# Residual FFN with common and per-sequence expert low-rank adapters

A Trainium2 kernel in raw Bass, and a series of changes to it. Each change is traced through the code, then its result is given.

Each of four steps handles two sequences: the up projection with its adapters, a ReLU, the down projection with its adapters, and the residual add. Operands are split into a rounded part and a remainder (`HI`, `LO`), and three of the four cross products are accumulated in PSUM. PE runs the matmuls; ACT rounds operands and evacuates PSUM; DVE forms remainders and adds the residual; GpSimd prepares the expert adapters; SP, with ACT for the first weights, issues the DMAs. Four `bank_h` and two `bank_o` banks serve the up and down tiles, `bank_low` the input adapter and `bank_t` the folded common weights and the transposes. Hand-written semaphore counts, which grow with `step`, order every buffer's refill behind its last reader.

## The reference

~~~python
import numpy as np
import jax
import jax.numpy as jnp
def _softmax(x, axis=-1):
    return jax.nn.softmax(x, axis=axis)
def _gelu(x):
    return jax.nn.gelu(x, approximate=True)
def _silu(x):
    return jax.nn.silu(x)
def _sigmoid(x):
    return jax.nn.sigmoid(x)
def _layernorm(x, axis=-1, eps=1e-05):
    m = jnp.mean(x, axis=axis, keepdims=True)
    v = jnp.var(x, axis=axis, keepdims=True)
    return (x - m) / jnp.sqrt(v + eps)
def _scatter_add(tgt, idx, src, axis=0):
    return tgt.at[idx].add(src)
def _segment_sum(src, seg, n):
    return jax.ops.segment_sum(src, seg, n)
kernel_name = 'mk_cond_resid_d1_seqx_r4_6250b3'
def setup_inputs(seed: int=0):
    np.random.seed(seed)
    _w = jnp.asarray
    def _rec_inputs():
        import jax
        import jax.numpy as jnp
        _rk = jax.random.key(seed)
        x = -0.0003929 + 0.9999 * jax.random.normal(jax.random.fold_in(_rk, 1), (8, 256, 256), jnp.float32)
        _lenS = 256 - jax.random.randint(jax.random.fold_in(_rk, 7), (8,), 0, max(1, 256 // 4) + 1, jnp.int32)
        _lenS2 = 256 - jax.random.randint(jax.random.fold_in(_rk, 8), (8,), 0, max(1, 256 // 4) + 1, jnp.int32)
        itok_B_0_7 = jax.random.randint(jax.random.fold_in(_rk, 11), (8,), 0, 8, jnp.int32)
        return (x, itok_B_0_7)
    x, itok_B_0_7 = _rec_inputs()
    def _L0_cond_setup():
        import jax, jax.numpy as jnp
        import numpy as np
        B, S, D, F = (32, 128, 256, 1024)
        R_COMMON, R_DOMAIN, E = (16, 16, 8)
        ALPHA = 2.0
        def _expert_lora(x, expert_ids, Wa, Wb):
            Ab = Wa[expert_ids]
            Bb = Wb[expert_ids]
            low = jnp.einsum('bsd,brd->bsr', x, Ab)
            return ALPHA * jnp.einsum('bsr,bor->bso', low, Bb)
        key = jax.random.key(seed)
        ks = jax.random.split(key, 12)
        sd = lambda k, shape: jax.random.normal(k, shape, dtype=jnp.float32) * (1.0 / np.sqrt(shape[-1]))
        return {'hidden_states': jax.random.normal(ks[0], (B, S, D), dtype=jnp.float32), 'expert_ids': jax.random.randint(ks[1], (B,), 0, E, dtype=jnp.int32), 'wi': sd(ks[2], (F, D)), 'wo': sd(ks[3], (D, F)), 'common_wi_a': sd(ks[4], (R_COMMON, D)), 'common_wi_b': sd(ks[5], (F, R_COMMON)), 'common_wo_a': sd(ks[6], (R_COMMON, F)), 'common_wo_b': sd(ks[7], (D, R_COMMON)), 'experts_wi_a': sd(ks[8], (E, R_DOMAIN, D)), 'experts_wi_b': sd(ks[9], (F, R_DOMAIN)) * jnp.ones((E, 1, 1)) * 0.0 + sd(ks[9], (E, F, R_DOMAIN)), 'experts_wo_a': sd(ks[10], (E, R_DOMAIN, F)), 'experts_wo_b': sd(ks[11], (E, D, R_DOMAIN))}
    _L0_cond_all = _L0_cond_setup()
    _L0_cond_in = {k: v for k, v in _L0_cond_all.items() if k in ('wi', 'wo', 'common_wi_a', 'common_wi_b', 'common_wo_a', 'common_wo_b', 'experts_wi_a', 'experts_wi_b', 'experts_wo_a', 'experts_wo_b')}
    del _L0_cond_all
    return {'x': x, 'itok_B_0_7': itok_B_0_7, 'L0_cond_wi': _L0_cond_in['wi'], 'L0_cond_wo': _L0_cond_in['wo'], 'L0_cond_common_wi_a': _L0_cond_in['common_wi_a'], 'L0_cond_common_wi_b': _L0_cond_in['common_wi_b'], 'L0_cond_common_wo_a': _L0_cond_in['common_wo_a'], 'L0_cond_common_wo_b': _L0_cond_in['common_wo_b'], 'L0_cond_experts_wi_a': _L0_cond_in['experts_wi_a'], 'L0_cond_experts_wi_b': _L0_cond_in['experts_wi_b'], 'L0_cond_experts_wo_a': _L0_cond_in['experts_wo_a'], 'L0_cond_experts_wo_b': _L0_cond_in['experts_wo_b']}
def reference(x, itok_B_0_7, L0_cond_wi, L0_cond_wo, L0_cond_common_wi_a, L0_cond_common_wi_b, L0_cond_common_wo_a, L0_cond_common_wo_b, L0_cond_experts_wi_a, L0_cond_experts_wi_b, L0_cond_experts_wo_a, L0_cond_experts_wo_b):
    import jax
    import jax.numpy as jnp
    def _L0_cond_ref(hidden_states, expert_ids, wi, wo, common_wi_a, common_wi_b, common_wo_a, common_wo_b, experts_wi_a, experts_wi_b, experts_wo_a, experts_wo_b):
        import jax, jax.numpy as jnp
        import numpy as np
        B, S, D, F = (32, 128, 256, 1024)
        R_COMMON, R_DOMAIN, E = (16, 16, 8)
        ALPHA = 2.0
        def _expert_lora(x, expert_ids, Wa, Wb):
            Ab = Wa[expert_ids]
            Bb = Wb[expert_ids]
            low = jnp.einsum('bsd,brd->bsr', x, Ab)
            return ALPHA * jnp.einsum('bsr,bor->bso', low, Bb)
        x = hidden_states
        hidden_i = jnp.einsum('bsd,fd->bsf', x, wi)
        hidden_i += ALPHA * jnp.einsum('bsr,fr->bsf', jnp.einsum('bsd,rd->bsr', x, common_wi_a), common_wi_b)
        hidden_i += _expert_lora(x, expert_ids, experts_wi_a, experts_wi_b)
        hidden_i = jax.nn.relu(hidden_i)
        hidden_o = jnp.einsum('bsf,df->bsd', hidden_i, wo)
        hidden_o += ALPHA * jnp.einsum('bsr,dr->bsd', jnp.einsum('bsf,rf->bsr', hidden_i, common_wo_a), common_wo_b)
        hidden_o += _expert_lora(hidden_i, expert_ids, experts_wo_a, experts_wo_b)
        return hidden_o
    x = x + _L0_cond_ref(x, itok_B_0_7, L0_cond_wi, L0_cond_wo, L0_cond_common_wi_a, L0_cond_common_wi_b, L0_cond_common_wo_a, L0_cond_common_wo_b, L0_cond_experts_wi_a, L0_cond_experts_wi_b, L0_cond_experts_wo_a, L0_cond_experts_wo_b)
    return x
_drawn_inputs = setup_inputs
def setup_inputs(seed=0):
    import zlib
    import numpy as np
    out = dict(_drawn_inputs(seed))
    spreads = {}
    factors = {}
    for name, (base, spread) in spreads.items():
        noise = np.random.default_rng([zlib.crc32(name.encode()), seed]).standard_normal(out[name].shape)
        drawn = base * np.exp(spread * noise) if base else spread * noise
        out[name] = jnp.asarray(drawn.astype(out[name].dtype))
    for name, factor in factors.items():
        out[name] = (out[name] * factor).astype(out[name].dtype)
    return out
~~~

## The kernel

This version passes the check below.

~~~python
from contextlib import ExitStack
import concourse.bass as bass
from concourse import mybir
F32 = mybir.dt.float32
F32R = mybir.dt.float32r
I32 = mybir.dt.int32
ALU = mybir.AluOpType
ACT = mybir.ActivationFunctionType
HI, LO = 0, 1
ALPHA = 2.0
def conditional_ffn(nc, xt, xn, ids, wit, wot, rec_p, rec_bi, bic, rec_bo, aoc, boc, out):
    P = 128
    STEPS, _, KD, T = xt.shape
    TT, D = xn.shape[2:]
    MF = wit.shape[1]
    F = MF * P
    E, BLK, _ = rec_bi.shape
    R = BLK // 2
    PAIR = 2
    S = T // PAIR
    B = STEPS * PAIR
    SEQ_TILES = TT // PAIR
    WIN = D + R
    WC = R + D + R
    AI = KD * 3 * BLK
    KF = 3 * BLK
    KB = 3 * R
    BANK = 512
    WARM_UP = 6
    NG = MF // 2
    assert T == BANK and KD * P == D and 4 * BLK == P
    WIN_AT, OUT_AT, RANK_AT, AO_AT = [0, R], [R, 0], [0, D], [0, R + D]
    COMMON_ROWS, EXPERT_ROWS = [(0, 1), (3, 5), (7, 8)], [(1, 3), (5, 7)]
    B_LO, LOW_REST = slice(0, BLK), slice(BLK, 2 * BLK)
    BO_LO, TL_REST = slice(0, R), slice(2 * R, 3 * R)
    PIECES = [(0, 1), (1, 2), (2, 4), (4, 6), (6, 8)]
    PIECE_OF = [0, 1, 2, 2, 3, 3, 4, 4]
    PIECE_LOAD = [0, 0, 1, 2, 2]
    with ExitStack() as ctx:
        def sb(name, shape, dt=F32):
            return ctx.enter_context(nc.sbuf_tensor(name, shape, dt))
        def sem(name):
            return ctx.enter_context(nc.semaphore(name))
        bank_h = [ctx.enter_context(nc.psum_tensor(f"bank_h{i}", [P, BANK], F32)) for i in range(4)]
        bank_o = [ctx.enter_context(nc.psum_tensor(f"bank_o{i}", [P, BANK], F32)) for i in range(2)]
        bank_low = ctx.enter_context(nc.psum_tensor("bank_low", [P, BANK], F32))
        bank_t = ctx.enter_context(nc.psum_tensor("bank_t", [P, BANK], F32))
        out_bank = [bank_o[0], bank_o[1], bank_h[0], bank_h[1]]
        def up_bank(step, m):
            if step == 0 and m >= 4:
                return bank_o[m - 4] if m < 6 else bank_h[m - 4]
            return bank_h[(m + 2) % 4]
        ident = sb("ident", [P, P])
        zeros = sb("zeros", [P, P])
        act_warm = sb("act_warm", [P, 1])
        idt = sb("idt", [1, B], I32)
        x_raw = sb("x_raw", [P, KD, T])
        x_res = sb("x_res", [P, 2, TT, D])
        wi_raw = sb("wi_raw", [P, MF, KD, P])
        wo_raw = sb("wo_raw", [P, MF, D])
        p_raw = sb("p_raw", [P, PAIR, AI + MF * R])
        bi_raw = sb("bi_raw", [P, PAIR, F])
        bo_raw = sb("bo_raw", [KB, PAIR, D])
        aoc_raw = sb("aoc_raw", [KB, F])
        boc_raw = sb("boc_raw", [KB, D])
        xT = [sb(f"xT{s}", [P, KD, T], F32R) for s in (HI, LO)]
        wiT = [sb(f"wiT{s}", [P, MF, KD, P], F32R) for s in (HI, LO)]
        wcat = [sb(f"wcat{s}", [P, MF, WC], F32R) for s in (HI, LO)]
        ai_stack = sb("ai_stack", [P, PAIR, KD, P], F32R)
        bi_stack = [sb(f"bi_stack{i}", [P, PAIR, F], F32R) for i in range(2)]
        bo_stack = sb("bo_stack", [KF, PAIR, D], F32R)
        aoc_stack = sb("aoc_stack", [P, F], F32R)
        boc_stack = sb("boc_stack", [P, D], F32R)
        low_stack = sb("low_stack", [P, T], F32R)
        hid = [sb(f"hid{s}", [P, MF, T], F32R) for s in (HI, LO)]
        lo_sb = [sb(f"lo_sb{i}", [P, KF // R, R]) for i in range(2)]
        lo_stack = [sb(f"lo_stack{i}", [KF, P], F32R) for i in range(2)]
        o_sb = sb("o_sb", [P, TT, D])
        ids_in, x_in, res_in = sem("ids_in"), [sem(f"x_in{k}") for k in range(KD)], sem("res_in")
        wi_in = [sem(f"wi_in{i}") for i in range(3)]
        wo_in, aoc_in, boc_in = sem("wo_in"), sem("aoc_in"), sem("boc_in")
        common_in = sem("common_in")
        p_in, bi_in = [sem(f"p_in{b}") for b in range(PAIR)], [sem(f"bi_in{b}") for b in range(PAIR)]
        bo_in = sem("bo_in")
        zeros_ready, ident_zero, ident_ready = sem("zeros_ready"), sem("ident_zero"), sem("ident_ready")
        pad_ready, bo_zero = sem("pad_ready"), sem("bo_zero")
        x_hi, x_lo = sem("x_hi"), sem("x_lo")
        wi0_hi, wi_hi, wi_lo = sem("wi0_hi"), sem("wi_hi"), sem("wi_lo")
        ai_hi, ai_ready = sem("ai_hi"), sem("ai_ready")
        bi_hi, bi_ready, bo_hi, bo_ready = sem("bi_hi"), sem("bi_ready"), sem("bo_hi"), sem("bo_ready")
        aoc_hi, aoc_lo, boc_hi, boc_lo = sem("aoc_hi"), sem("aoc_lo"), sem("boc_hi"), sem("boc_lo")
        prod_done, wo_sum, wo_hi, wo_lo = sem("prod_done"), sem("wo_sum"), sem("wo_hi"), sem("wo_lo")
        ao_hi, ao_ready = sem("ao_hi"), [sem(f"ao_ready{b}") for b in range(PAIR)]
        low_done, low_hi, low_lo = sem("low_done"), sem("low_hi"), sem("low_lo")
        up_done, hid_hi, hid_lo = sem("up_done"), sem("hid_hi"), sem("hid_lo")
        main_done, lo_copied = sem("main_done"), sem("lo_copied")
        tl_done, tl_hi, tl_lo = sem("tl_done"), sem("tl_hi"), sem("tl_lo")
        fin_done, added, stored = sem("fin_done"), sem("added"), sem("stored")
        def ai_part(b):
            return p_raw[:, b, 0:AI].rearrange("p (k c) -> p k c", k=KD)
        def rank_rows(span):
            return slice(span[0] * R, span[1] * R)
        def ao_part(b):
            return p_raw[:, b, AI:].rearrange("p (m r) -> p m r", r=R)
        block = ctx.enter_context(nc.Block())
        @block.sync
        def _(sp):
            def load_x(step):
                if step:
                    sp.wait_ge(x_lo, step * KD)
                for k in range(KD):
                    sp.dma_start(x_raw[:, k, :], xt[step, :, k, :]).then_inc(x_in[k], 16)
            def load_res(step):
                if step >= 2:
                    sp.wait_ge(added, (step - 1) * TT)
                sp.dma_start(x_res[:, step % 2, :, :], xn[step]).then_inc(res_in, 16)
            def experts(step):
                return [sp.value_load(idt[0:1, step * PAIR + b:step * PAIR + b + 1], min_val=0, max_val=E - 1)
                        for b in range(PAIR)]
            def gather_bi(step, e, b):
                if step:
                    sp.wait_ge(bi_ready, step * PAIR)
                for span in EXPERT_ROWS:
                    sp.dma_start(bi_raw[rank_rows(span), b, :], rec_bi[bass.ds(e, 1), :, :].rearrange("o r f -> (o r) f")
                                 ).then_inc(bi_in[b], 16)
            def gather_bo(step, e, b):
                if step:
                    sp.wait_ge(bo_ready, step)
                sp.dma_start(bo_raw[:, b, :], rec_bo[bass.ds(e, 1), :, :].rearrange("o r d -> (o r) d")).then_inc(bo_in, 16)
            def gather_p(step, e, b):
                if step:
                    sp.wait_ge(ao_ready[b], step)
                sp.dma_start(p_raw[:, b, :], rec_p[bass.ds(e, 1), :, :].rearrange("o p n -> (o p) n")).then_inc(p_in[b], 16)
            def store(step, t):
                sp.wait_ge(added, step * TT + t + 1)
                sp.dma_start(out[step, :, t, :], o_sb[:, t, :]).then_inc(stored, 16)
            sp.dma_start(idt[:, :], ids.rearrange("(o n) -> o n", o=1)).then_inc(ids_in, 16)
            load_x(0)
            sp.wait_ge(ids_in, 16)
            first = experts(0)
            for b in range(PAIR):
                gather_p(0, first[b], b)
            for b in range(PAIR):
                gather_bi(0, first[b], b)
            for span in COMMON_ROWS:
                n = span[1] - span[0]
                sp.dma_start(bi_raw[rank_rows(span), :, :], bic[0:n * R, :].unsqueeze(1).broadcast_to([n * R, PAIR, F])
                             ).then_inc(common_in, 16)
            sp.dma_start(wi_raw[:, 4:, :, :], wit[:, 4:, :, :]).then_inc(wi_in[2], 16)
            sp.dma_start(aoc_raw[:, :], aoc).then_inc(aoc_in, 16)
            sp.dma_start(boc_raw[:, :], boc).then_inc(boc_in, 16)
            sp.dma_start(wo_raw[:, :, :], wot).then_inc(wo_in, 16)
            for b in range(PAIR):
                gather_bo(0, first[b], b)
            load_res(0)
            for step in range(STEPS):
                if step + 1 < STEPS:
                    load_x(step + 1)
                    load_res(step + 1)
                    e = experts(step + 1)
                    for b in range(PAIR):
                        gather_bi(step + 1, e[b], b)
                    for b in range(PAIR):
                        gather_p(step + 1, e[b], b)
                    for b in range(PAIR):
                        gather_bo(step + 1, e[b], b)
                for t in range(TT):
                    store(step, t)
            sp.wait_ge(stored, STEPS * TT * 16)
        @block.gpsimd
        def _(pool):
            def stack_ai(step):
                for b in range(PAIR):
                    pool.wait_ge(p_in[b], (step + 1) * 16)
                    if step:
                        pool.wait_ge(low_done, step)
                        pool.wait_ge(bo_ready, step)
                    nc.gpsimd.tensor_copy(ai_stack[:, b, :, 0:3 * BLK], ai_part(b)).then_inc(ai_hi, 1)
                for b in range(PAIR):
                    pool.wait_ge(ai_hi, step * PAIR + b + 1)
                    nc.gpsimd.tensor_tensor(ai_stack[:, b, :, 3 * BLK:], ai_part(b)[:, :, BLK:2 * BLK],
                                            ai_stack[:, b, :, BLK:2 * BLK].bitcast(F32), ALU.subtract).then_inc(ai_ready, 1)
            def stack_bi_hi(step):
                for b in range(PAIR):
                    if step == 0:
                        pool.wait_ge(common_in, len(COMMON_ROWS) * 16)
                    if step >= 2:
                        pool.wait_ge(up_done, (step - 1) * MF)
                    pool.wait_ge(bi_in[b], (step + 1) * len(EXPERT_ROWS) * 16)
                    nc.gpsimd.tensor_copy(bi_stack[step % 2][:, b, :], bi_raw[:, b, :]).then_inc(bi_hi, 1)
            def stack_bi_rest(step):
                for b in range(PAIR):
                    pool.wait_ge(bi_hi, (step + 1) * PAIR)
                    rows = bi_stack[step % 2][B_LO, b, :]
                    nc.gpsimd.tensor_tensor(rows, bi_raw[B_LO, b, :], rows.bitcast(F32), ALU.subtract).then_inc(bi_ready, 1)
            def stack_bo(step):
                if step:
                    pool.wait_ge(fin_done, step * TT)
                pool.wait_ge(bo_in, (step + 1) * PAIR * 16)
                pool.wait_ge(ao_ready[PAIR - 1], step + 1)
                nc.gpsimd.tensor_copy(bo_stack[0:KB, :, :], bo_raw[:, :, :]).then_inc(bo_hi, 1)
                pool.wait_ge(bo_hi, step + 1)
                rows = bo_stack[BO_LO, :, :]
                nc.gpsimd.tensor_tensor(rows, bo_raw[BO_LO, :, :], rows.bitcast(F32), ALU.subtract).then_inc(bo_ready, 1)
            def place_ao(step, b):
                if step:
                    pool.wait_ge(main_done, (step - 1) * TT + (b + 1) * SEQ_TILES)
                    pool.wait_ge(bi_ready, (step + 1) * PAIR)
                cols = slice(AO_AT[b], AO_AT[b] + R)
                nc.gpsimd.tensor_copy(wcat[HI][:, :, cols], ao_part(b)).then_inc(ao_hi, 1)
                pool.wait_ge(ao_hi, step * PAIR + b + 1)
                nc.gpsimd.tensor_tensor(wcat[LO][:, :, cols], ao_part(b), wcat[HI][:, :, cols].bitcast(F32),
                                        ALU.subtract).then_inc(ao_ready[b], 1)
            nc.gpsimd.memset(ident[:, :], 0.0).then_inc(ident_zero, 1)
            pool.wait_ge(ident_zero, 1)
            nc.gpsimd.affine_select(out=ident[:, :], in_=ident[:, :], compare_op=ALU.not_equal, fill=1.0, base=0,
                                    pattern=[[-1, P]], channel_multiplier=1).then_inc(ident_ready, 1)
            nc.gpsimd.memset(boc_stack[:, :].bitcast(F32), 0.0).then_inc(pad_ready, 1)
            nc.gpsimd.memset(aoc_stack[:, :].bitcast(F32), 0.0).then_inc(pad_ready, 1)
            nc.gpsimd.memset(bo_stack[:, :, :].bitcast(F32), 0.0).then_inc(bo_zero, 1)
            stack_ai(0)
            stack_bi_hi(0)
            pool.wait_ge(aoc_hi, 1)
            pool.wait_ge(bi_hi, PAIR)
            rows = aoc_stack[TL_REST, :]
            nc.gpsimd.tensor_tensor(rows, aoc_raw[TL_REST, :], rows.bitcast(F32), ALU.subtract).then_inc(aoc_lo, 1)
            pool.wait_ge(aoc_lo, 1)
            for i in range(NG):
                pool.wait_ge(wo_hi, i + 1)
                to = [wcat[s][:, 2 * i:2 * i + 2, R:R + D] for s in (HI, LO)]
                nc.gpsimd.tensor_tensor(to[LO], wo_raw[:, 2 * i:2 * i + 2, :], to[HI].bitcast(F32),
                                        ALU.subtract).then_inc(wo_lo, 1)
            for b in range(PAIR):
                place_ao(0, b)
            pool.wait_ge(bo_zero, 1)
            stack_bo(0)
            for step in range(1, STEPS):
                stack_ai(step)
                stack_bi_hi(step)
                stack_bi_rest(step)
                for b in range(PAIR):
                    place_ao(step, b)
                stack_bo(step)
        @block.scalar
        def _(act):
            act.dma_start(wi_raw[:, 0:2, :, :], wit[:, 0:2, :, :]).then_inc(wi_in[0], 16)
            act.dma_start(wi_raw[:, 2:4, :, :], wit[:, 2:4, :, :]).then_inc(wi_in[1], 16)
            act.wait_ge(zeros_ready, 1)
            nc.scalar.copy(act_warm[:, :], zeros[:, 0:1])
            def split_x(step):
                for k in range(KD):
                    act.wait_ge(x_in[k], (step + 1) * 16)
                    if step:
                        act.wait_ge(up_done, step * MF)
                    nc.scalar.copy(xT[HI][:, k, :], x_raw[:, k, :]).then_inc(x_hi, 1)
            def split_wi(i):
                a, z = PIECES[i]
                act.wait_ge(wi_in[PIECE_LOAD[i]], 16)
                nc.scalar.copy(wiT[HI][:, a:z, :, :], wi_raw[:, a:z, :, :]).then_inc(wi_hi, 1)
            def split_wo(i):
                act.wait_ge(wo_sum, i + 1)
                nc.scalar.copy(wcat[HI][:, 2 * i:2 * i + 2, R:R + D], wo_raw[:, 2 * i:2 * i + 2, :]).then_inc(wo_hi, 1)
            def low_part(step):
                act.wait_ge(low_done, step + 1)
                nc.scalar.mul(low_stack[:, :], bank_low[:, :], ALPHA).then_inc(low_hi, 1)
            def hidden(step, m):
                act.wait_ge(up_done, step * MF + m + 1)
                nc.scalar.activation(hid[HI][:, m, :], up_bank(step, m)[:, :], ACT.Relu).then_inc(hid_hi, 1)
            def low_copy(step, t):
                act.wait_ge(main_done, step * TT + t + 1)
                at = RANK_AT[t // SEQ_TILES]
                ranks = out_bank[t][:, at:at + R]
                nc.scalar.copy(lo_sb[t % 2][:, :, :], ranks.unsqueeze(1).broadcast_to([P, KF // R, R])).then_inc(lo_copied, 1)
            def turned(step, t):
                act.wait_ge(tl_done, step * TT + t + 1)
                nc.scalar.mul(lo_stack[t % 2][:, :], bank_t[0:KF, t * P:(t + 1) * P], ALPHA).then_inc(tl_hi, 1)
            split_x(0)
            for i in range(1, len(PIECES)):
                split_wi(i)
            act.wait_ge(aoc_in, 16)
            act.wait_ge(pad_ready, 2)
            nc.scalar.copy(aoc_stack[0:KB, :], aoc_raw[:, :]).then_inc(aoc_hi, 1)
            act.wait_ge(boc_in, 16)
            nc.scalar.mul(boc_stack[0:KB, :], boc_raw[:, :], ALPHA).then_inc(boc_hi, 1)
            low_part(0)
            hidden(0, 0)
            hidden(0, 1)
            split_wo(0)
            split_wo(1)
            hidden(0, 2)
            hidden(0, 3)
            hidden(0, 4)
            hidden(0, 5)
            split_wo(2)
            split_wo(3)
            hidden(0, 6)
            hidden(0, 7)
            for step in range(STEPS):
                more = step + 1 < STEPS
                if step:
                    for m in range(MF):
                        hidden(step, m)
                if more:
                    split_x(step + 1)
                for t in range(TT - 1):
                    low_copy(step, t)
                    turned(step, t)
                low_copy(step, TT - 1)
                if more:
                    low_part(step + 1)
                turned(step, TT - 1)
        @block.vector
        def _(dve):
            def rest(to, src, scale, hi):
                op = ALU.max if scale is None else ALU.mult
                return nc.vector.scalar_tensor_tensor(out=to, in0=src, scalar=0.0 if scale is None else scale,
                                                      in1=hi.bitcast(F32), op0=op, op1=ALU.subtract)
            def rest_x(step, k):
                dve.wait_ge(x_hi, step * KD + k + 1)
                nc.vector.tensor_tensor(xT[LO][:, k, :], x_raw[:, k, :], xT[HI][:, k, :].bitcast(F32),
                                        ALU.subtract).then_inc(x_lo, 1)
            def rest_wi(i):
                a, z = PIECES[i]
                if i:
                    dve.wait_ge(wi_hi, i)
                else:
                    dve.wait_ge(wi0_hi, 1)
                nc.vector.tensor_tensor(wiT[LO][:, a:z, :, :], wi_raw[:, a:z, :, :], wiT[HI][:, a:z, :, :].bitcast(F32),
                                        ALU.subtract).then_inc(wi_lo, 1)
            def rest_bi(b):
                dve.wait_ge(bi_hi, b + 1)
                rows = bi_stack[0][B_LO, b, :]
                nc.vector.tensor_tensor(rows, bi_raw[B_LO, b, :], rows.bitcast(F32), ALU.subtract).then_inc(bi_ready, 1)
            def rest_low(step):
                dve.wait_ge(low_hi, step + 1)
                rows = low_stack[LOW_REST, :]
                rest(rows, bank_low[LOW_REST, :], ALPHA, rows).then_inc(low_lo, 1)
            def hidden_rest(step, m):
                dve.wait_ge(hid_hi, step * MF + m + 1)
                rest(hid[LO][:, m, :], up_bank(step, m)[:, :], None, hid[HI][:, m, :]).then_inc(hid_lo, 1)
            def wo_add(i):
                dve.wait_ge(prod_done, i + 1)
                dve.wait_ge(wo_in, 16)
                rows = wo_raw[:, 2 * i:2 * i + 2, :]
                nc.vector.tensor_tensor(rows, bank_t[:, :].rearrange("p (j d) -> p j d", d=D), rows, ALU.add).then_inc(wo_sum, 1)
            def turned_rest(step, t):
                dve.wait_ge(tl_hi, step * TT + t + 1)
                rows = lo_stack[t % 2][TL_REST, :]
                rest(rows, bank_t[TL_REST, t * P:(t + 1) * P], ALPHA, rows).then_inc(tl_lo, 1)
            def add(step, t):
                b = t // SEQ_TILES
                dve.wait_ge(fin_done, step * TT + t + 1)
                if t == 0:
                    dve.wait_ge(res_in, (step + 1) * 16)
                    if step:
                        dve.wait_ge(stored, step * TT * 16)
                nc.vector.tensor_tensor(o_sb[:, t, :], out_bank[t][:, OUT_AT[b]:OUT_AT[b] + D], x_res[:, step % 2, t, :],
                                        ALU.add).then_inc(added, 1)
            nc.vector.memset(zeros[:, :], 0.0).then_inc(zeros_ready, 1)
            dve.wait_ge(wi_in[0], 16)
            nc.vector.tensor_copy(wiT[HI][:, 0:1, :, :], wi_raw[:, 0:1, :, :]).then_inc(wi0_hi, 1)
            rest_wi(0)
            rest_x(0, 0)
            rest_x(0, 1)
            for i in range(1, len(PIECES)):
                rest_wi(i)
            for b in range(PAIR):
                rest_bi(b)
            dve.wait_ge(boc_hi, 1)
            rest(boc_stack[BO_LO, :], boc_raw[BO_LO, :], ALPHA, boc_stack[BO_LO, :]).then_inc(boc_lo, 1)
            rest_low(0)
            hidden_rest(0, 0)
            hidden_rest(0, 1)
            wo_add(0)
            wo_add(1)
            hidden_rest(0, 2)
            hidden_rest(0, 3)
            hidden_rest(0, 4)
            hidden_rest(0, 5)
            wo_add(2)
            wo_add(3)
            hidden_rest(0, 6)
            hidden_rest(0, 7)
            for step in range(STEPS):
                more = step + 1 < STEPS
                if step:
                    for m in range(MF):
                        hidden_rest(step, m)
                turned_rest(step, 0)
                if more:
                    rest_x(step + 1, 0)
                add(step, 0)
                if more:
                    rest_x(step + 1, 1)
                turned_rest(step, 1)
                add(step, 1)
                turned_rest(step, 2)
                add(step, 2)
                if more:
                    rest_low(step + 1)
                turned_rest(step, 3)
                add(step, 3)
        @block.tensor
        def _(pe):
            def up_main(step, m):
                bank = up_bank(step, m)
                if step == 0:
                    if m >= 6:
                        pe.wait_ge(hid_lo, m - 5)
                else:
                    if m in (2, 3):
                        pe.wait_ge(added, (step - 1) * TT + m + 1)
                    if m >= 4:
                        pe.wait_ge(hid_lo, step * MF + m - 3)
                for i, (sw, sx, k) in enumerate((sw, sx, k) for sw, sx in ((HI, HI), (LO, HI), (HI, LO))
                                                for k in range(KD)):
                    if step == 0:
                        if sw == HI and sx == HI and k == 0:
                            if m == 0:
                                pe.wait_ge(wi0_hi, 1)
                            else:
                                pe.wait_ge(wi_hi, PIECE_OF[m])
                        if m == 0 and sw == HI:
                            pe.wait_ge(x_hi if sx == HI else x_lo, k + 1)
                        if sw == LO and k == 0:
                            pe.wait_ge(wi_lo, PIECE_OF[m] + 1)
                    nc.tensor.matmul(bank[:, :], wiT[sw][:, m, k, :], xT[sx][:, k, :], start=(i == 0), stop=False)
            def low_in(step):
                pe.wait_ge(x_lo, (step + 1) * KD)
                pe.wait_ge(ai_ready, (step + 1) * PAIR)
                for b in range(PAIR):
                    cols = slice(b * S, (b + 1) * S)
                    for k in range(KD):
                        for s in (HI, LO):
                            last = nc.tensor.matmul(bank_low[:, cols], ai_stack[:, b, k, :], xT[s][:, k, cols],
                                                    start=(k == 0 and s == HI), stop=(k == KD - 1 and s == LO))
                last.then_inc(low_done, 1)
            def up_lora(step, m):
                if m == 0:
                    pe.wait_ge(low_lo, step + 1)
                    pe.wait_ge(bi_ready, (step + 1) * PAIR)
                for b in range(PAIR):
                    cols = slice(b * S, (b + 1) * S)
                    last = nc.tensor.matmul(up_bank(step, m)[:, cols], bi_stack[step % 2][:, b, m * P:(m + 1) * P],
                                            low_stack[:, cols], start=False, stop=(b == PAIR - 1))
                last.then_inc(up_done, 1)
            def product(i):
                if i == 0:
                    pe.wait_ge(aoc_lo, 1)
                    pe.wait_ge(boc_lo, 1)
                else:
                    pe.wait_ge(wo_sum, i)
                for jj in range(2):
                    m = 2 * i + jj
                    last = nc.tensor.matmul(bank_t[:, jj * D:(jj + 1) * D], aoc_stack[:, m * P:(m + 1) * P], boc_stack[:, :],
                                            start=(jj == 0), stop=(jj == 1))
                last.then_inc(prod_done, 1)
            def main(step, t, tiles):
                b = t // SEQ_TILES
                tok = slice(t * P, (t + 1) * P)
                win = slice(WIN_AT[b], WIN_AT[b] + WIN)
                if 0 in tiles and t % SEQ_TILES == 0:
                    pe.wait_ge(ao_ready[b], step + 1)
                for m in tiles:
                    if t == 0:
                        pe.wait_ge(hid_lo, step * MF + max(m + 1, 5))
                        if step == 0 and m % 2 == 0:
                            pe.wait_ge(wo_lo, m // 2 + 1)
                    if t == 1 and m == 0:
                        pe.wait_ge(hid_lo, step * MF + 6)
                    for i, (sh, sw) in enumerate(((HI, HI), (HI, LO), (LO, HI))):
                        last = nc.tensor.matmul(out_bank[t][:, 0:WIN], hid[sh][:, m, tok], wcat[sw][:, m, win],
                                                start=(m == 0 and i == 0), stop=(m == MF - 1 and i == 2))
                if MF - 1 in tiles:
                    last.then_inc(main_done, 1)
            def turn(step, t):
                pe.wait_ge(lo_copied, step * TT + t + 1)
                nc.tensor.transpose(bank_t[0:KF, t * P:(t + 1) * P], lo_sb[t % 2][:, :, :].rearrange("p i r -> p (i r)"),
                                    ident[:, :]).then_inc(tl_done, 1)
            def fin(step, t):
                b = t // SEQ_TILES
                pe.wait_ge(tl_lo, step * TT + t + 1)
                if t == 0:
                    pe.wait_ge(bo_ready, step + 1)
                nc.tensor.matmul(out_bank[t][:, OUT_AT[b]:OUT_AT[b] + D], lo_stack[t % 2][:, :], bo_stack[:, b, :],
                                 start=False, stop=True, skip_group_check=True).then_inc(fin_done, 1)
            first_half, second_half = range(MF // 2), range(MF // 2, MF)
            def down(step, more):
                main(step, 0, range(MF))
                main(step, 1, first_half)
                turn(step, 0)
                main(step, 1, second_half)
                fin(step, 0)
                main(step, 2, first_half)
                turn(step, 1)
                main(step, 2, second_half)
                fin(step, 1)
                main(step, 3, first_half)
                turn(step, 2)
                main(step, 3, second_half)
                fin(step, 2)
                if more:
                    low_in(step + 1)
                turn(step, 3)
                if more:
                    up_main(step + 1, 0)
                fin(step, 3)
            pe.wait_ge(zeros_ready, 1)
            for _ in range(WARM_UP):
                nc.tensor.matmul(bank_h[0][:, 0:P], zeros[:, :], zeros[:, :], start=True, stop=True)
            up_main(0, 0)
            up_main(0, 1)
            up_main(0, 2)
            up_main(0, 3)
            low_in(0)
            up_main(0, 4)
            up_lora(0, 0)
            up_lora(0, 1)
            product(0)
            up_main(0, 5)
            product(1)
            up_lora(0, 2)
            up_lora(0, 3)
            up_main(0, 6)
            up_lora(0, 4)
            up_lora(0, 5)
            product(2)
            up_main(0, 7)
            product(3)
            up_lora(0, 6)
            up_lora(0, 7)
            pe.wait_ge(ident_ready, 1)
            for step in range(STEPS):
                if step:
                    for m in range(1, MF + 1):
                        if m < MF:
                            up_main(step, m)
                        up_lora(step, m - 1)
                down(step, step + 1 < STEPS)
def kernel(**inputs):
    import numpy as np
    import concourse.bacc as bacc
    from concourse.bass_utils import run_bass_kernel_spmd
    P, PAIR = 128, 2
    x, ids = np.asarray(inputs["x"]), np.asarray(inputs["itok_B_0_7"])
    w = {n[len("L0_cond_"):]: np.asarray(a) for n, a in inputs.items() if n.startswith("L0_cond_")}
    B, S, D = x.shape
    F = w["wi"].shape[0]
    E, R, _ = w["experts_wi_a"].shape
    KD, MF, Q, U = D // P, F // P, B // PAIR, S // P
    xt = x.reshape(Q, PAIR * S, KD, P).transpose(0, 3, 2, 1)
    xn = x.reshape(Q, PAIR * U, P, D).transpose(0, 2, 1, 3)
    wit = w["wi"].reshape(MF, P, KD, P).transpose(3, 0, 2, 1)
    wot = w["wo"].reshape(D, MF, P).transpose(2, 1, 0)
    ai = w["experts_wi_a"].reshape(E, R, KD, P).transpose(0, 3, 2, 1)
    aic = np.broadcast_to(w["common_wi_a"].reshape(R, KD, P).transpose(2, 1, 0), (E, P, KD, R))
    ao = w["experts_wo_a"].reshape(E, R, MF, P).transpose(0, 3, 2, 1)
    ai = np.concatenate([aic, ai, ai, aic, aic, ai], 3)
    rec_p = np.concatenate([ai.reshape(E, P, -1), ao.reshape(E, P, -1)], 2)
    rec_bi = np.tile(w["experts_wi_b"].transpose(0, 2, 1), (1, 2, 1))
    bic = np.tile(w["common_wi_b"].T, (2, 1))
    rec_bo = np.tile(w["experts_wo_b"].transpose(0, 2, 1), (1, 3, 1))
    aoc, boc = np.tile(w["common_wo_a"], (3, 1)), np.tile(w["common_wo_b"].T, (3, 1))
    nc = bacc.Bacc("TRN2", target_bir_lowering=False, num_devices=1)
    arrays, args = {}, []
    for name, a in (("xt", xt), ("xn", xn), ("ids", ids), ("wit", wit), ("wot", wot), ("rec_p", rec_p), ("rec_bi", rec_bi),
                    ("bic", bic), ("rec_bo", rec_bo), ("aoc", aoc), ("boc", boc)):
        a = np.ascontiguousarray(a)
        arrays[f"in_{name}"] = a
        args.append(nc.dram_tensor(f"in_{name}", a.shape, mybir.dt.from_np(a.dtype), kind="ExternalInput").ap())
    args.append(nc.dram_tensor("out_0", (Q, P, PAIR * U, D), F32, kind="ExternalOutput").ap())
    conditional_ffn(nc, *args)
    result = run_bass_kernel_spmd(nc, [arrays], core_ids=[0])
    return result.results[0]["out_0"].transpose(0, 2, 1, 3).reshape(B, S, D)
~~~

## The check

Each version is built for the chip and then run in the instruction-level simulator with its race detector on. The run must end, and the outputs must be finite and agree with the reference within bounds. A version can fail by a data race (a PSUM bank conflict among them), a semaphore race, a deadlock, NaN or inf, wrong values, a read of memory that it has not written, or a refusal by the build. The simulator fills memory that was never written with NaN and refuses most reads of bytes that still belong to an earlier tile.

## Change 1, to the kernel above

~~~diff
--- before.py
+++ after.py
@@ -190,7 +190,7 @@
                     nc.gpsimd.tensor_copy(bi_stack[step % 2][:, b, :], bi_raw[:, b, :]).then_inc(bi_hi, 1)
             def stack_bi_rest(step):
                 for b in range(PAIR):
-                    pool.wait_ge(bi_hi, (step + 1) * PAIR)
+                    pool.wait_ge(bi_hi, step * PAIR + b + 1)
                     rows = bi_stack[step % 2][B_LO, b, :]
                     nc.gpsimd.tensor_tensor(rows, bi_raw[B_LO, b, :], rows.bitcast(F32), ALU.subtract).then_inc(bi_ready, 1)
             def stack_bo(step):
~~~

In `stack_bi_rest`, the subtraction for half `b` now waits for `bi_hi` to reach `step * PAIR + b + 1` instead of `(step + 1) * PAIR`. Two things are to be checked: whether that count implies that the copy into `bi_stack[step % 2][:, b, :]` has finished, and whether `bi_ready` at `(step + 1) * PAIR` still covers both halves for `up_lora` and `gather_bi`.

`stack_bi_hi` raises `bi_hi` once per half, on the copy into `bi_stack[step % 2][:, b, :]`. Earlier steps contribute `step * PAIR`, so half 0 brings the count to `step * PAIR + 1` and half 1 to `step * PAIR + 2`. The Trainium skill, page "GPSIMD Engine Reference", says an instruction completes when all eight cores are done, and each core finishes its share before it starts the next. These 128-partition copies therefore complete in order, and the count implies half `b`. For `b` = 0 the copy of half 1 may still run, but the subtraction touches half 0 only. Its rows `B_LO`, 0 to 31, start at partition 0, so cores 0 and 1 serve them in both instructions.

`bi_ready` gains two from `rest_bi` in step 0 and two per `stack_bi_rest`. Step `step` cannot add to it before `gather_bi(step)` has seen `step * PAIR`, because `stack_bi_hi` waits on `bi_in[b]`. Reaching `(step + 1) * PAIR` thus needs both subtractions, each behind its own copy, which covers `up_lora` and the next refill of `bi_raw`.

Verdict: it passes the check.

Result: the version passed the check.

## Change 2, to the kernel above

~~~diff
--- before.py
+++ after.py
@@ -205,7 +205,6 @@
             def place_ao(step, b):
                 if step:
                     pool.wait_ge(main_done, (step - 1) * TT + (b + 1) * SEQ_TILES)
-                    pool.wait_ge(bi_ready, (step + 1) * PAIR)
                 cols = slice(AO_AT[b], AO_AT[b] + R)
                 nc.gpsimd.tensor_copy(wcat[HI][:, :, cols], ao_part(b)).then_inc(ao_hi, 1)
                 pool.wait_ge(ao_hi, step * PAIR + b + 1)
~~~

For steps after the first, `place_ao` no longer waits on `bi_ready` before copying into `wcat[HI]`. Two things are to be checked: whether the `main_done` wait alone covers the previous step's last reads of the `wcat` columns being rewritten, and whether `ao_ready[b]` lets `gather_p` refill `p_raw` only after every read of it by `stack_ai` and `place_ao`.

`AO_AT` places half 0 in `wcat` columns 0 to 15 and half 1 in columns 272 to 287. `WIN_AT` gives token tiles 0 and 1 columns 0 to 271, and tiles 2 and 3 columns 16 to 287. Half 0's columns are thus read only by tiles 0 and 1, half 1's only by tiles 2 and 3. `main` raises `main_done` on each tile's last matmul, and matmuls complete in program order. The wait for `(step - 1) * TT + (b + 1) * SEQ_TILES` is 2 past the earlier steps for half 0 and 4 for half 1, which covers those reads.

`gather_p` waits for `ao_ready[b]`, raised by the subtraction in `place_ao`, which waited on `ao_hi` for its copy. `stack_ai` stands ahead on the Pool queue, all these instructions span 128 partitions, and each core works in order. Completion on all eight cores therefore covers every read of `p_raw`.

The subtraction in `stack_bi_rest` may still run beside `place_ao`. It touches `bi_stack` and `bi_raw`, and both instructions start at partition 0, so one core serves the same partitions in each. `up_lora` waits on `bi_ready` itself.

Verdict: it passes the check.

Result: the version passed the check.

## Change 3, to the kernel above

~~~diff
--- before.py
+++ after.py
@@ -422,7 +422,7 @@
                                 pe.wait_ge(wi_hi, PIECE_OF[m])
                         if m == 0 and sw == HI:
                             pe.wait_ge(x_hi if sx == HI else x_lo, k + 1)
-                        if sw == LO and k == 0:
+                        if i == 1:
                             pe.wait_ge(wi_lo, PIECE_OF[m] + 1)
                     nc.tensor.matmul(bank[:, :], wiT[sw][:, m, k, :], xT[sx][:, k, :], start=(i == 0), stop=False)
             def low_in(step):
@@ -508,11 +508,10 @@
             pe.wait_ge(zeros_ready, 1)
             for _ in range(WARM_UP):
                 nc.tensor.matmul(bank_h[0][:, 0:P], zeros[:, :], zeros[:, :], start=True, stop=True)
-            up_main(0, 0)
-            up_main(0, 1)
-            up_main(0, 2)
+            for m in range(3):
+                up_main(0, m)
+            low_in(0)
             up_main(0, 3)
-            low_in(0)
             up_main(0, 4)
             up_lora(0, 0)
             up_lora(0, 1)
~~~

In step 0, `up_main` now waits on `wi_lo` one matmul earlier, and `low_in(0)` is issued before `up_main(0, 3)`. Two things are to be checked: whether the producers of `wi_lo`, `x_lo` and `ai_ready` can reach the awaited counts without PE work queued behind those waits, and whether every read of `wiT[LO]` still follows the `wi_lo` wait for its piece.

`wi_lo` comes from `rest_wi` on DVE, which waits on DVE's own `wi0_hi` or on ACT's `wi_hi`. `split_wi` needs only `wi_in`. `x_lo` comes from `rest_x` behind `split_x(0)`, which needs only `x_in[k]`, its `up_done` wait being under `if step:`. `ai_ready` comes from `stack_ai(0)`, which needs `p_in[b]` and its own `ai_hi`. SP and ACT issue these loads after waiting on `ids_in` at most. No chain contains a PE semaphore, so `wi_lo` reaches 5, `x_lo` 2 and `ai_ready` 2 while PE stands at any of the waits. `low_in(0)` writes `bank_low`, which no `up_main` touches.

The six matmuls of `up_main` run `HI`-`HI` at `i` 0 and 1, `LO`-`HI` at 2 and 3, and `HI`-`LO` at 4 and 5. `wiT[LO]` is read only at `i` 2 and 3, after the wait at `i == 1` in the same call. That wait asks for `PIECE_OF[m] + 1`: 1, 2, 3, 3, 4, 4, 5, 5 for the eight tiles. DVE raises `wi_lo` once per piece in order, so each count includes the tile's own piece.

Verdict: it passes the check.

Result: the version passed the check.

## Change 4, to the kernel above

~~~diff
--- before.py
+++ after.py
@@ -197,7 +197,6 @@
                 if step:
                     pool.wait_ge(fin_done, step * TT)
                 pool.wait_ge(bo_in, (step + 1) * PAIR * 16)
-                pool.wait_ge(ao_ready[PAIR - 1], step + 1)
                 nc.gpsimd.tensor_copy(bo_stack[0:KB, :, :], bo_raw[:, :, :]).then_inc(bo_hi, 1)
                 pool.wait_ge(bo_hi, step + 1)
                 rows = bo_stack[BO_LO, :, :]
~~~

`stack_bo` no longer waits on `ao_ready[PAIR - 1]` before copying `bo_raw` into `bo_stack`. Two things are to be checked: whether `bo_zero`, `fin_done` and `bo_in` together order that copy against the memset, the previous step's `fin` reads and the gather, and whether everything that waits on `bo_ready` has its own ordering behind `place_ao(step, 1)` where it needs it.

The memset of `bo_stack` raises `bo_zero`, awaited before `stack_bo(0)`. Outside `stack_bo` itself, only `fin` reads `bo_stack`, and it raises `fin_done` four times per step, so the wait for `step * TT` covers all earlier reads. Each `gather_bo` adds 16 to `bo_in`, two per step, and the wait for `(step + 1) * PAIR * 16` needs both. The copy into `bo_stack[0:KB, :, :]` is ordered on all three sides.

`bo_ready` is raised by a subtraction on `BO_LO`, rows 0 to 15, which core 0 alone serves. It still implies that `place_ao(step, 1)` has finished on every core, because an instruction completes when all eight cores are done and each core works in order. Of its waiters, `gather_bo` refills only `bo_raw`. `fin` reads `bo_stack` and `lo_stack`, and the matmuls that read half 1's `wcat` columns follow `pe.wait_ge(ao_ready[b], step + 1)` at token tile 2. `stack_ai` reads `p_raw` after `p_in[b]`, whose `gather_p` waited on `ao_ready[b]`.

`place_ao` and `stack_bo` both start at partition 0, so each core meets its own partitions in queue order.

Verdict: it passes the check.

Result: the version passed the check.

## Change 5, on top of change 1

~~~diff
--- before.py
+++ after.py
@@ -47,8 +47,8 @@
         bank_t = ctx.enter_context(nc.psum_tensor("bank_t", [P, BANK], F32))
         out_bank = [bank_o[0], bank_o[1], bank_h[0], bank_h[1]]
         def up_bank(step, m):
-            if step == 0 and m >= 4:
-                return bank_o[m - 4] if m < 6 else bank_h[m - 4]
+            if step == 0 and m in (4, 5):
+                return bank_o[m - 4]
             return bank_h[(m + 2) % 4]
         ident = sb("ident", [P, P])
         zeros = sb("zeros", [P, P])
@@ -174,7 +174,6 @@
                     pool.wait_ge(p_in[b], (step + 1) * 16)
                     if step:
                         pool.wait_ge(low_done, step)
-                        pool.wait_ge(bo_ready, step)
                     nc.gpsimd.tensor_copy(ai_stack[:, b, :, 0:3 * BLK], ai_part(b)).then_inc(ai_hi, 1)
                 for b in range(PAIR):
                     pool.wait_ge(ai_hi, step * PAIR + b + 1)
@@ -197,7 +196,6 @@
                 if step:
                     pool.wait_ge(fin_done, step * TT)
                 pool.wait_ge(bo_in, (step + 1) * PAIR * 16)
-                pool.wait_ge(ao_ready[PAIR - 1], step + 1)
                 nc.gpsimd.tensor_copy(bo_stack[0:KB, :, :], bo_raw[:, :, :]).then_inc(bo_hi, 1)
                 pool.wait_ge(bo_hi, step + 1)
                 rows = bo_stack[BO_LO, :, :]
@@ -205,7 +203,6 @@
             def place_ao(step, b):
                 if step:
                     pool.wait_ge(main_done, (step - 1) * TT + (b + 1) * SEQ_TILES)
-                    pool.wait_ge(bi_ready, (step + 1) * PAIR)
                 cols = slice(AO_AT[b], AO_AT[b] + R)
                 nc.gpsimd.tensor_copy(wcat[HI][:, :, cols], ao_part(b)).then_inc(ao_hi, 1)
                 pool.wait_ge(ao_hi, step * PAIR + b + 1)
@@ -221,10 +218,8 @@
             stack_ai(0)
             stack_bi_hi(0)
             pool.wait_ge(aoc_hi, 1)
-            pool.wait_ge(bi_hi, PAIR)
             rows = aoc_stack[TL_REST, :]
             nc.gpsimd.tensor_tensor(rows, aoc_raw[TL_REST, :], rows.bitcast(F32), ALU.subtract).then_inc(aoc_lo, 1)
-            pool.wait_ge(aoc_lo, 1)
             for i in range(NG):
                 pool.wait_ge(wo_hi, i + 1)
                 to = [wcat[s][:, 2 * i:2 * i + 2, R:R + D] for s in (HI, LO)]
~~~

Step 0 tiles 6 and 7 move to `bank_h[0]` and `bank_h[1]`, and five GpSimd waits, on `bo_ready`, `ao_ready`, `bi_ready`, `bi_hi` and `aoc_lo`, go away. Two things are to be checked: whether the accesses to `p_raw`, `wcat`, `bo_stack` and `aoc_stack` stay ordered by the remaining waits, and whether `hid_lo` at `m - 5` covers the last reads of the banks `up_main` rewrites.

`gather_p` refills `p_raw` only after `ao_ready[b]`, `main_done` covers the `wcat` columns, and `bo_zero`, `fin_done` and `bo_in` cover `bo_stack`. For `aoc_stack`, the Pool queue runs `stack_bi_hi(0)` and then a subtraction on `TL_REST`, rows 32 to 47. The copy of half 1 spans 128 partitions, so core 2 reads `bi_raw` rows 32 to 47. The subtraction starts at partition 32 with 16 rows, and its cores count from its first partition, so core 0 reads the same partitions.

Only `pool.wait_ge(aoc_hi, 1)` stands between them. ACT raises `aoc_hi` after `aoc_in` and `pad_ready`, neither of which follows the copy. The last Pool completion awaited is `ai_hi` at 2, which precedes both bi copies. Core 0 can finish its share of the copy and start the subtraction while core 2 is still copying, which is a race.

`hid_lo` is a second fault: tile 6 waits for 1, but `bank_h[0]` holds tile 2, which needs 3. It is met later, because `product(0)` waits on `aoc_lo` ahead of `up_main(0, 6)`.

Verdict: it fails with a data race.

Result: the version failed with a data race.

~~~text
RaceCondition: Serialization hazard (Pool instruction with Q7 core 2 reading SBUF partitions 32-47 then Pool instruction with Q7 core 0 reading SBUF partitions 32-47): the earlier instruction is Pool instruction #16 and engine Pool is only synchronized with Pool instructions through #12 when the current instruction issues; two Q7 cores both reading, or both writing, the same 16 SBUF partitions at the same time can corrupt data and hang the Pool engine (seen on trn2 hardware). Make the Pool engine wait for the earlier instruction's completion before it issues the current one.
Earlier instruction:
I-352 :  PL TensorCopy wait:S[bi_in1]>=32 out=[dt.float32r@bi_stack0_set+1024:[[2048, 128], [1, 1024]]] in=[dt.float32@bi_raw_set+1024:[[2048, 128], [1, 1024]]]  update:S[bi_hi]++1
Current instruction:
[cut]
~~~

## Change 6, to the kernel above

~~~diff
--- before.py
+++ after.py
@@ -174,7 +174,6 @@
                     pool.wait_ge(p_in[b], (step + 1) * 16)
                     if step:
                         pool.wait_ge(low_done, step)
-                        pool.wait_ge(bo_ready, step)
                     nc.gpsimd.tensor_copy(ai_stack[:, b, :, 0:3 * BLK], ai_part(b)).then_inc(ai_hi, 1)
                 for b in range(PAIR):
                     pool.wait_ge(ai_hi, step * PAIR + b + 1)
~~~

For steps after the first, `stack_ai` no longer waits on `bo_ready` before copying into `ai_stack`. Two things are to be checked: whether `p_in[b]` guarantees that the new record is in `p_raw` and that `place_ao` has finished with the old one, and whether `low_done` at `step` covers every read of `ai_stack` by the previous `low_in`.

`gather_p(step, e, b)` adds 16 to `p_in[b]` once per step, and for later steps SP issues it only after `sp.wait_ge(ao_ready[b], step)`. The `step`-th increment of `ao_ready[b]` is the previous `place_ao` subtraction, the last read of the old record, itself behind the `ao_hi` wait for its copy. `p_in[b]` at `(step + 1) * 16` therefore means that the old record was finished with and the new one has landed.

Outside `stack_ai` itself, only `low_in` reads `ai_stack`. Its eight matmuls end in one that raises `low_done`, and the Trainium skill, page "TensorE: Matmul & The Clock Gate", says matmuls complete in program order. `low_done` at `step` covers all reads of the previous step, and the next `low_in` waits for `ai_ready` at `(step + 1) * PAIR`, which both new subtractions must raise.

The previous `stack_bo` subtraction may still run. It uses `bo_raw` and `bo_stack` on rows 0 to 15, and the `ai_stack` copy also starts at partition 0. Core 0 serves those rows in both, one after the other. `fin` and `gather_bo` keep their own `bo_ready` waits.

Verdict: it passes the check.

Result: the version passed the check.
